# A change to a kernel

A Trainium2 kernel in raw Bass. Each change is traced through the code before it is run; then its result is given, and at the end why.

## The inputs

From the reference program:

~~~python
kernel_name = 'mk_conv_preact_d2_conv_nchw64_342b7c'
~~~

The reference program's inputs, by name, type and shape:

~~~text
x: float32 [16, 64, 224, 224]
L0_conv_weight: float32 [64, 64, 3, 3]
L0_conv_bias: float32 [64]
L0_conv_channel_mask: bool [64]
L0_conv_input_channel_mask: bool [64]
L1_conv_w_1xk: float32 [16, 1, 1, 31]
L1_conv_b_1xk: float32 [16]
L1_conv_w_kx1: float32 [16, 1, 31, 1]
L1_conv_b_kx1: float32 [16]
L1_conv_w1: float32 [64, 64, 1, 1]
L1_conv_b1: float32 [64]
~~~

## The kernel

This version passes the check below.

~~~python
from contextlib import ExitStack
import concourse.bass as bass
from concourse import mybir
F32 = mybir.dt.float32
F16 = mybir.dt.float16
U8 = mybir.dt.uint8
ALU = mybir.AluOpType
ACT = mybir.ActivationFunctionType
AX = mybir.AxisListType
P = 128
PSUM_COLS = 512
def conv_preact_kernel(nc, x, w_co, w_ci, bias0, cmask, imask, k_v, k_h, b_h, b_v, w1t, b1,
                       ident, group_avg, pick, x1_sel, out):
    NI, C, H, W = x.shape
    HH = H // 2
    BL = 4
    CH = HH // BL
    SPLIT = k_v.shape[0]
    K = k_v.shape[1]
    PAD = K // 2
    BAND = HH + PAD
    TW = BAND + PAD
    ZW = W + 2
    RING = 4 * BL
    XS = 7
    SB = 12
    SA0 = 8
    SX = CH - SB
    N = 2 * W
    ZS = 64.0
    BIAS = 256
    WS = 512.0
    SUMS = 16
    PAIRS = SPLIT // 2
    DG = 4
    assert 2 * C == P and H == W and CH % 4 == 0 and CH % XS == 0 and CH % DG == 0 and SB % 4 == 0 and SA0 % 4 == 0
    assert SUMS + PAIRS + 2 < CH - 1 and CH - SB <= 18 and CH - SA0 <= 20
    halves = (slice(0, C), slice(C, P))
    s_dram = nc.dram_tensor("s_x1_split", (SPLIT, H, W), F32, kind="Internal").ap()
    d_dram = nc.dram_tensor("s_dw_out", (SPLIT, H, W), F32, kind="Internal").ap()
    skew = nc.dram_tensor("s_taps", (2 * SPLIT, HH, 2 * P + 1), F32, kind="Internal")
    with ExitStack() as ctx:
        def sb(name, shape, dt=F32):
            return ctx.enter_context(nc.sbuf_tensor(name, shape, dt))
        def sem(name):
            return ctx.enter_context(nc.semaphore(name))
        x1 = sb("x1", [P, HH, W])
        xt = sb("xt", [P, XS, BL, W])
        z32 = sb("z32", [P, 2, BL, W])
        zh = sb("zh", [P, RING, ZW], F16)
        zl = sb("zl", [P, RING, ZW], F16)
        xe = sb("xe", [P, W])
        e32 = sb("e32", [P, W])
        eh = sb("eh", [P, ZW], F16)
        el = sb("el", [P, ZW], F16)
        xs = sb("xs", [P, 2, BL, W])
        gt = sb("gt", [P, 2, BL, W])
        toe = sb("toe", [HH, 2 * SPLIT, TW])
        zt = sb("zt", [HH, 4, 2, W])
        pa = sb("pa", [HH, 4, 2, W])
        work = sb("work", [P, 4, 2, W])
        wt = sb("wt", [P, 2, 9, C], F16)
        w1s = sb("w1s", [P, C])
        w1n = sb("w1n", [P, C])
        gavg = sb("gavg", [P, P])
        ones = sb("ones", [P, P])
        pick_sb = sb("pick_sb", [P, SPLIT])
        sel = sb("sel", [P, 2])
        st1 = sb("st1", [P, 2 * CH, 6])
        st2 = sb("st2", [P, 2 * CH, 6])
        mv = sb("mv", [P, 2, 2])
        v = sb("v", [P, 40])
        bcin = sb("bcin", [P, 2 * SPLIT])
        bc = sb("bc", [P, 2 * SPLIT])
        dbias = sb("dbias", [HH, SPLIT, 2])
        m8 = sb("m8", [P, 2], U8)
        bhv = sb("bhv", [1, 2, SPLIT])
        ps = ctx.enter_context(nc.psum_tensor("ps", [P, 8, PSUM_COLS], F32))
        def col(k):
            return v[:, k:k + 1]
        (B0, B1, SOUT, MINV, MAXV, AMAX, RAMAX, CM, IM, M1, R1, NB1, RS2, SH2, BU, T0, T1,
         PW) = range(18)
        (MU, DM, SQ, VE, R0, NT), (MU2, DM2, SQ2, VE2, R02, NT2) = range(18, 24), range(24, 30)
        GATE, GATE2 = 30, 31
        dt_ = work[0:HH]
        def flat(ap):
            return ap.rearrange("p a b -> p (a b)")
        wco_sb = flat(x1[:, 1:4, :])[:, 0:9 * C]
        wci_sb = flat(x1[:, 4:7, :])[:, 0:9 * C].rearrange("p (t c) -> p t c", c=C)
        wsc = flat(x1[:, 7:10, :])[:, 0:9 * C].rearrange("p (t c) -> p t c", c=C)
        rb = x1[:, 10, 0:C]
        idn = x1[0:C, 11, 0:C]
        dia = x1[0:C, 12, 0:C]
        taps = flat(pa[0:2 * SPLIT, 0])[:, 0:2 * P]
        def vsum(c):
            home = (gt[:], work[:])[c // (SPLIT // 2)]
            return home.rearrange("p a b w -> p (a b) w")[:, c % (SPLIT // 2), :]
        first = [xs[:, 0], xs[:, 1], gt[:, 0], gt[:, 1]]
        params_in, taps_in, taps_out, toe_in = map(sem, ("params_in", "taps_in", "taps_out", "toe_in"))
        prep = sem("prep")
        prep_pe = sem("prep_pe")
        x_in = [sem(f"x_in{k}") for k in range(XS)]
        first_in = [sem(f"first_in{k}") for k in range(4)]
        s_in = [sem(f"s_in{k}") for k in range(4)]
        edge_in = [sem(f"edge_in{h}") for h in range(2)]
        edge_zh = [sem(f"edge_zh{h}") for h in range(2)]
        edge_z32 = [sem(f"edge_z32{h}") for h in range(2)]
        edge_zl = [sem(f"edge_zl{h}") for h in range(2)]
        stat_used = sem("stat_used")
        zh_done, z32_done, zl_done = sem("zh_done"), sem("z32_done"), sem("zl_done")
        conv_top, conv_done, evac_done = sem("conv_top"), sem("conv_done"), sem("evac_done")
        st2_done, saved = sem("st2_done"), sem("saved")
        g1_step, g1_mm, g1_pow = sem("g1_step"), sem("g1_mm"), sem("g1_pow")
        g2_step, g2_mm, g2_pow = sem("g2_step"), sem("g2_mm"), sem("g2_pow")
        zt_in = [sem(f"zt_in{k}") for k in range(4)]
        znorm, va_done = sem("znorm"), sem("va_done")
        pa_done, vb_done, dw_done = sem("pa_done"), sem("vb_done"), sem("dw_done")
        d_out = [sem(f"d_out{k}") for k in range(4)]
        d_in = [sem(f"d_in{k}") for k in range(CH // DG)]
        r_in = [sem(f"r_in{k}") for k in range(4)]
        mix_done = sem("mix_done")
        gelu_done, sum_done = sem("gelu_done"), sem("sum_done")
        o_out = [sem(f"o_out{k}") for k in range(4)]
        CV0, EV0, ZL0 = 3, 7, 2
        G1_STEPS, G1_MMS = 11, 2
        G2_STEPS, G2_MMS = 15, 4
        QS = SPLIT // 4
        XU = CH // XS
        OU = CH // 4
        block = ctx.enter_context(nc.Block())
        def images(eng, phase, between):
            phase(-1, False, True, True)
            with eng.Fori(0, NI - 2) as n:
                between(n, True, True)
                phase(n, True, True, True)
            between(NI - 2, True, False)
            phase(NI - 2, True, True, False)
            between(NI - 1, False, False)
            phase(NI - 1, True, False, False)
        def last(n):
            return isinstance(n, int) and n == NI - 1
        def conv_bank(c):
            return 2 * (c % 2)
        def mix_bank(n, j):
            return 4 + 2 * (j % 2) if last(n) else 4
        def result(j):
            if j % 4 < 2:
                return gt[:, j % 2]
            return work[:, 2 * (j % 2):2 * (j % 2) + 2].rearrange("p a b w -> p (a b) w")
        def early(m):
            return SA0 if isinstance(m, int) and m == 1 else SB
        def stats_home(m, k):
            return first[k % 4 if k < early(m) else k % 2]
        def stats_sem(m, k):
            return s_in[k % 4 if k < early(m) else k % 2]
        def stats_count(m, k):
            e = early(m)
            use = k // 4 if k < e else e // 4 + (k - e) // 2
            b = k % 4 if k < e else k % 2
            if isinstance(m, int) and m == 1:
                return 32 * (use + 1)
            per = SB // 4 + (SX // 2 if b < 2 else 0)
            before = SA0 // 4 + ((CH - SA0) // 2 if b < 2 else 0)
            return 32 * (before + per * (m - 2) + use + 1)
        def ring(c):
            return slice(BL * (c % 4), BL * (c % 4) + BL)
        both = (0, 1)
        def load_stats(eng, m, k, hs):
            e = early(m)
            if k < 4:
                eng.wait_ge(stat_used, m * CH + 3)
            else:
                eng.wait_ge(stat_used, m * CH + k - (4 if k < e + 2 else 2) + 4)
            for h in hs:
                r = HH * h + BL * k
                eng.dma_start(stats_home(m, k)[halves[h]], x[m][:, r:r + BL, :]).then_inc(stats_sem(m, k), 16)
        def load_x(eng, m, c, hs):
            eng.wait_ge(evac_done, m * CH + c + 1)
            for h in hs:
                r = HH * h + BL * c
                eng.dma_start(xt[halves[h], c % XS], x[m][:, r:r + BL, :]).then_inc(x_in[c % XS], 16)
        @block.sync
        def _(sp):
            def store(n, j):
                sp.wait_ge(sum_done, n * CH + j + 2)
                for h, half in enumerate(halves):
                    r = HH * h + BL * j
                    sp.dma_start(out[n][:, r:r + BL, :], result(j)[half]).then_inc(o_out[j % 4], 16)
            def save(m, c, k):
                sp.wait_ge(evac_done, m * CH + c + k + EV0)
                for h in range(2):
                    r = HH * h + BL * c
                    sp.dma_start(s_dram[:, r:r + BL * k, :], x1[C * h:C * h + SPLIT, BL * c:BL * (c + k), :]
                                 ).then_inc(saved, 16)
            def load_edge(m, h):
                sp.wait_ge(edge_z32[h], m)
                r = HH - h
                sp.dma_start(xe[halves[h], :], x[m][:, r, :]).then_inc(edge_in[h], 16)
            def load_first(t, u):
                k = 4 * t + u
                if not (isinstance(t, int) and t == 0):
                    sp.wait_ge(stat_used, k)
                for h, half in enumerate(halves):
                    sp.dma_start(first[u][half], x[0][:, bass.ds(HH * h + k * BL, BL), :]
                                 ).then_inc(first_in[u], 16)
            for u in range(4):
                load_first(0, u)
            for half in halves:
                masks = [m.bitcast(U8).rearrange("a c -> c a") for m in (cmask, imask)]
                for dst, src in ((wco_sb[half], w_co), (wci_sb[half], w_ci), (v[half, B0:B0 + 1], bias0),
                                 (v[half, B1:B1 + 1], b1), (m8[half, 0:1], masks[0]),
                                 (m8[half, 1:2], masks[1])):
                    sp.dma_start(dst, src).then_inc(params_in, 16)
            sp.dma_start(idn, ident).then_inc(params_in, 16)
            sp.dma_start(gavg[:], group_avg).then_inc(params_in, 16)
            sp.dma_start(pick_sb[:], pick).then_inc(params_in, 16)
            sp.dma_start(sel[:], x1_sel).then_inc(params_in, 16)
            sp.dma_start(bhv[:, 0, :], b_h).then_inc(params_in, 16)
            sp.dma_start(bhv[:, 1, :], b_v).then_inc(params_in, 16)
            sp.wait_ge(prep, 1)
            off = HH - 1
            sp.dma_start(taps[0:SPLIT, off:off + K], k_v).then_inc(taps_in, 16)
            sp.dma_start(taps[SPLIT:2 * SPLIT, off:off + K], k_h).then_inc(taps_in, 16)
            for half in halves:
                sp.dma_start(w1s[half, :], w1t).then_inc(taps_in, 16)
            with sp.Fori(1, CH // 4) as t:
                for u in range(4):
                    load_first(t, u)
            load_edge(0, 1)
            for c in range(6):
                load_x(sp, 0, c, both)
            load_edge(0, 0)
            for k in range(SA0 + 1):
                load_stats(sp, 1, k, both)
            def skew_out():
                sp.wait_ge(taps_in, 64)
                sp.dma_start(skew.ap()[:, :, 0:2 * P],
                             taps.rearrange("f (a k) -> f a k", a=1).broadcast_to([2 * SPLIT, HH, 2 * P])
                             ).then_inc(taps_out, 16)
            def toe_back():
                sp.wait_ge(taps_out, 16)
                sp.dma_start(toe[:], bass.AP(skew, off, [[2 * P, HH], [HH * (2 * P + 1), 2 * SPLIT], [1, TW]])
                             ).then_inc(toe_in, 16)
            def phase(n, mix, conv, stats):
                m = n + 1
                ahead = SB if mix else SA0
                for j in range(CH):
                    if mix:
                        store(n, j)
                    if conv:
                        if j + 6 < CH:
                            load_x(sp, m, j + 6, both)
                        elif stats:
                            if j + 6 == CH:
                                load_edge(m + 1, 1)
                            load_x(sp, m + 1, j + 6 - CH, both)
                            if j == CH - 1:
                                load_edge(m + 1, 0)
                    if stats and j + ahead + 1 < CH:
                        load_stats(sp, m + 1, j + ahead + 1, both)
                    if conv and j == CH - 1:
                        save(m, j - 1, 1)
                        save(m, j, 1)
                    elif conv and j and j % 2 == 0:
                        save(m, j - 2, 2)
                    if not mix and j == 1:
                        skew_out()
                    if not mix and j == 3:
                        toe_back()
            def between(n, conv, stats):
                if stats:
                    for k in range(2):
                        load_stats(sp, n + 2, k, both)
                    for u in (0, 1):
                        sp.wait_ge(o_out[u], 1 + 32 * OU * n)
                    for k in range(2, 4):
                        load_stats(sp, n + 2, k, both)
                sp.wait_ge(saved, (n + 1) * 16 * (CH + 2))
                def load_plane(c):
                    sp.dma_start(zt[:, c % 4], s_dram[c:c + 1].rearrange("a (m p) w -> p (a m) w", m=2)
                                 ).then_inc(zt_in[c % 4], 16)
                for c in range(4):
                    load_plane(c)
                for c in range(SPLIT - 4):
                    sp.wait_ge(va_done, n * SPLIT + c + 1)
                    load_plane(c + 4)
                    if stats and c + 4 < SB + 1:
                        load_stats(sp, n + 2, c + 4, both)
            images(sp, phase, between)
            for u in range(4):
                sp.wait_ge(o_out[u], 1 + 32 * OU * NI)
        @block.gpsimd
        def _(pool):
            def power(step, count, ve, r0, done):
                pool.wait_ge(step, count)
                nc.gpsimd.tensor_tensor(col(r0), col(ve), col(PW), ALU.pow).then_inc(done, 1)
            def rest(m, c):
                big = m * CH + c
                pool.wait_ge(conv_top, big + 1)
                pool.wait_ge(zh_done, big + 1)
                pool.wait_ge(z32_done, big + 1)
                nc.gpsimd.tensor_tensor(zl[:, ring(c), 1:W + 1], z32[:, c % 2], zh[:, ring(c), 1:W + 1],
                                        ALU.subtract).then_inc(zl_done, 1)
            power(g1_step, 5, VE, R0, g1_pow)
            rest(0, 0)
            rest(0, 1)
            rest(0, 2)
            def phase(n, mix, conv, stats):
                m = n + 1
                for j in range(CH):
                    if conv and j + 3 < CH:
                        rest(m, j + 3)
                    if stats and j == CH - 4:
                        power(g1_step, G1_STEPS * (n + 2) + 5, VE, R0, g1_pow)
                    if stats and j + 3 >= CH:
                        rest(m + 1, j + 3 - CH)
            def between(n, conv, stats):
                power(g2_step, G2_STEPS * n + 7, VE2, R02, g2_pow)
            images(pool, phase, between)
        @block.scalar
        def _(act):
            def norm(m, c):
                big = m * CH + c
                act.wait_ge(x_in[c % XS], 32 * (XU * m + c // XS + 1))
                act.wait_ge(conv_top, big + 1)
                if c == 0:
                    act.wait_ge(g1_step, G1_STEPS * (m + 1))
                nc.scalar.activation(zh[:, ring(c), 1:W + 1], xt[:, c % XS], ACT.Identity,
                                     bias=col(NB1), scale=col(R1)).then_inc(zh_done, 1)
                act.wait_ge(zl_done, big + 1)
                nc.scalar.activation(z32[:, c % 2], xt[:, c % XS], ACT.Identity,
                                     bias=col(NB1), scale=col(R1)).then_inc(z32_done, 1)
            def norm_edge(m, h):
                half = halves[h]
                act.wait_ge(edge_in[h], 16 * (m + 1))
                act.wait_ge(edge_zl[h], m)
                if h == 0:
                    act.wait_ge(conv_done, m * CH + CV0)
                nc.scalar.activation(eh[half, 1:W + 1], xe[half, :], ACT.Identity,
                                     bias=v[half, NB1:NB1 + 1], scale=v[half, R1:R1 + 1]).then_inc(edge_zh[h], 1)
                nc.scalar.activation(e32[half, :], xe[half, :], ACT.Identity,
                                     bias=v[half, NB1:NB1 + 1], scale=v[half, R1:R1 + 1]).then_inc(edge_z32[h], 1)
            norm(0, 0)
            norm_edge(0, 1)
            norm(0, 1)
            norm(0, 2)
            def load_d(q):
                k = DG * BL
                for h in range(2):
                    r = HH * h + k * q
                    act.dma_start(x1[C * h:C * h + SPLIT, k * q:k * q + k, :], d_dram[:, r:r + k, :]
                                 ).then_inc(d_in[q], 16)
            def restore(n, j):
                act.wait_ge(mix_done, n * CH + j + 1)
                if j >= 4:
                    act.wait_ge(sum_done, n * CH + j - 2)
                for h in range(2):
                    r = HH * h + BL * j
                    act.dma_start(x1[C * h:C * h + SPLIT, BL * j:BL * j + BL, :], s_dram[:, r:r + BL, :]
                                 ).then_inc(r_in[j % 4], 16)
            def phase(n, mix, conv, stats):
                m = n + 1
                def gelu(j):
                    restore(n, j)
                    if stats and j < 2:
                        act.wait_ge(stat_used, (m + 1) * CH + SB + 3)
                    act.wait_ge(o_out[j % 4], 1 + 32 * (OU * n + j // 4))
                    g, b = result(j), mix_bank(n, j)
                    nc.scalar.activation(flat(g[:, 0:2]), ps[:, b, 0:N], ACT.Gelu, bias=col(BU), scale=1.0)
                    for h in range(2):
                        ins = nc.scalar.activation(flat(g[halves[h], 2:4]), ps[halves[1 - h], b + 1, 0:N],
                                                   ACT.Gelu, bias=v[halves[h], BU:BU + 1], scale=1.0)
                    ins.then_inc(gelu_done, 1)
                if mix:
                    gelu(0)
                for j in range(CH):
                    if conv:
                        if j + 3 < CH:
                            norm(m, j + 3)
                        elif stats:
                            norm(m + 1, j + 3 - CH)
                            if j + 3 == CH:
                                norm_edge(m + 1, 1)
                        if j == 4:
                            norm_edge(m, 0)
                    if mix:
                        if j % DG == 0 and j // DG + 2 < CH // DG:
                            load_d(j // DG + 2)
                        if j + 1 < CH:
                            gelu(j + 1)
            def between(n, conv, stats):
                act.wait_ge(g2_step, G2_STEPS * (n + 1))
                def plane_norm(c):
                    act.wait_ge(zt_in[c % 4], 16 * (QS * n + c // 4 + 1))
                    nc.scalar.activation(zt[:, c % 4], zt[:, c % 4], ACT.Identity, bias=bc[0:HH, c + SPLIT:c + SPLIT + 1],
                                         scale=bc[0:HH, c:c + 1]).then_inc(znorm, 1)
                def plane_turn(c):
                    act.wait_ge(va_done, n * SPLIT + c + 1)
                    act.wait_ge(vb_done, n * SPLIT + c + 1)
                    nc.scalar.copy(flat(pa[:, c % 4]), ps[0:HH, 4 + c % 2, 0:N]).then_inc(pa_done, 1)
                def store_plane(c):
                    act.wait_ge(dw_done, n * SPLIT + c + 3)
                    act.dma_start(d_dram[c:c + 1].rearrange("a (m p) w -> p (a m) w", m=2), dt_[:, c % 4]
                                  ).then_inc(d_out[c % 4], 16)
                for c in range(3):
                    plane_norm(c)
                for c in range(SPLIT):
                    plane_turn(c)
                    if c + 3 < SPLIT:
                        plane_norm(c + 3)
                    if c >= 3:
                        store_plane(c - 3)
                for c in range(SPLIT - 3, SPLIT):
                    store_plane(c)
                for u in range(4):
                    act.wait_ge(d_out[u], 1 + (n + 1) * 16 * QS)
                for q in range(2):
                    load_d(q)
            images(act, phase, between)
        @block.tensor
        def _(pe):
            convs, tails, mixes = (pe.alloc_register(name) for name in ("convs", "tails", "mixes"))
            pe.reg_mov(convs, EV0 - 1)
            pe.reg_mov(tails, ZL0 + 2)
            pe.reg_mov(mixes, 1)
            def turn(count, most):
                return pe.snap(count, min_val=0, max_val=most)
            def wait_turn(sem, at, count, step=1):
                pe.wait_ge(sem, at)
                pe.reg_add(count, count, step)
            pe.wait_ge(prep, 8)
            nc.tensor.matmul(ps[:, 7, 0:C], ones[0:C, :], dia, start=True, stop=True).then_inc(prep_pe, 1)
            def group(step, count, mm, out_col, rhs):
                pe.wait_ge(step, count)
                nc.tensor.matmul(ps[:, 7, out_col:out_col + 1], gavg[:], rhs, start=True, stop=True).then_inc(mm, 1)
            def tile_of(h, g):
                return halves[h if g == 0 else 1 - h]
            TILES = ((0, 0), (1, 0), (0, 1), (1, 1))
            def pieces(c, h, g, ky):
                got = []
                for e in range(2):
                    i = BL * c + 2 * g + ky - 1 + e
                    if i in (-1, HH):
                        if (i == -1) == (h == 1):
                            got.append((True, 0, 1, e))
                    elif got and not got[-1][0] and got[-1][1] + 1 == i % RING:
                        got[-1] = (False, got[-1][1], 2, 0)
                    else:
                        got.append((False, i % RING, 1, e))
                return got
            def conv_chunk(m, c):
                big = m * CH + c
                at = turn(convs, NI * CH + EV0)
                pe.wait_ge(zh_done, big + 1)
                pe.wait_ge(zl_done, big + 1 + ZL0)
                if c in (0, CH - 1):
                    pe.wait_ge(edge_zl[c == 0], m + 1)
                wait_turn(evac_done, at, convs)
                terms = ((0, zh, eh), (1, zh, eh), (0, zl, el))
                rows = (1, 0, 2) if c % 4 == 0 else (0, 1, 2)
                late = []
                for q, ky in enumerate(rows):
                    if q == 2 and c < CH - 1:
                        at = turn(tails, NI * CH + ZL0 + 2)
                        pe.wait_ge(zh_done, big + 2)
                        wait_turn(zl_done, at, tails, 2 if c == CH - 2 else 1)
                    for t, (hl, zz, ee) in enumerate(terms):
                        for kx in range(3):
                            for h, g in TILES:
                                for edge, row, nr, e in pieces(c, h, g, ky):
                                    if edge:
                                        late.append((hl, ee, ky, kx, h, g, e))
                                        continue
                                    ins = nc.tensor.matmul(
                                        ps[tile_of(h, g), conv_bank(c) + g, e * W:(e + nr) * W],
                                        wt[halves[h], hl, 3 * ky + kx, :], zz[halves[h], row:row + nr, kx:kx + W],
                                        start=(q == 0 and t == 0 and kx == 0), stop=(q == 2 and t == 2 and kx == 2),
                                        skip_group_check=True)
                    if ky == 0:
                        ins.then_inc(conv_top, 1)
                for hl, ee, ky, kx, h, g, e in late:
                    ins = nc.tensor.matmul(ps[tile_of(h, g), conv_bank(c) + g, e * W:(e + 1) * W],
                                           wt[halves[h], hl, 3 * ky + kx, :], ee[halves[h], kx:kx + W],
                                           start=False, stop=True, skip_group_check=True)
                ins.then_inc(conv_done, 1)
            def mix_chunk(n, j):
                at = turn(mixes, NI * CH + 1)
                pe.wait_ge(d_in[j // DG], 32 * (n + 1))
                if last(n):
                    pe.wait_ge(gelu_done, n * CH + j + (0 if j >= 2 else 1))
                else:
                    wait_turn(gelu_done, at, mixes)
                for h, g in TILES:
                    r = BL * j + 2 * g
                    ins = nc.tensor.matmul(ps[tile_of(h, g), mix_bank(n, j) + g, 0:N], w1n[halves[h], :],
                                           x1[halves[h], r:r + 2, :], start=True, stop=True)
                ins.then_inc(mix_done, 1)
            group(g1_step, 1, g1_mm, 0, mv[:, 0, 0:1])
            group(g1_step, 4, g1_mm, 1, col(VE))
            conv_chunk(0, 0)
            def column_sums(k):
                if k == 0:
                    pe.wait_ge(toe_in, 16)
                if k >= 2:
                    pe.wait_ge(prep, 12 + k - 1)
                for e in range(2):
                    o = ps[0:HH, 4 + k % 2, e * H:(e + 1) * H]
                    nc.tensor.matmul(o[:, 0:BAND], ones[0:HH, 0:HH], toe[:, 2 * k + e, PAD:TW], start=(e == 0),
                                     stop=False, skip_group_check=True)
                    ins = nc.tensor.matmul(o[:, H - BAND:H], ones[0:HH, 0:HH], toe[:, 2 * k + e, 0:BAND],
                                           start=False, stop=(e == 1), skip_group_check=True)
                ins.then_inc(prep_pe, 1)
            def filter_bias(k):
                pe.wait_ge(prep, 12 + k + 1)
                for c in (2 * k, 2 * k + 1):
                    for m in range(2):
                        ins = nc.tensor.matmul(ps[0:HH, 6, BIAS + 2 * c + m:BIAS + 2 * c + m + 1],
                                               vsum(c)[0:1, m * HH:(m + 1) * HH], ones[0:1, 0:1],
                                               start=True, stop=True)
                if k == PAIRS - 1:
                    ins.then_inc(prep_pe, 1)
            def phase(n, mix, conv, stats):
                m = n + 1
                if not mix:
                    conv_chunk(m, 1)
                if mix:
                    for j in range(3):
                        mix_chunk(n, j)
                for j in range(CH):
                    if conv and j + 2 < CH:
                        conv_chunk(m, j + 2)
                    if mix and j + 3 < CH:
                        mix_chunk(n, j + 3)
                    if stats and j == CH - 8:
                        group(g1_step, G1_STEPS * (m + 1) + 1, g1_mm, 0, mv[:, 0, 0:1])
                    if stats and j == CH - 7:
                        group(g1_step, G1_STEPS * (m + 1) + 4, g1_mm, 1, col(VE))
                    if stats and j == CH - 1:
                        conv_chunk(m + 1, 0)
                    if not mix:
                        if SUMS <= j < SUMS + PAIRS:
                            column_sums(j - SUMS)
                        if SUMS + 2 <= j < SUMS + 2 + PAIRS:
                            filter_bias(j - SUMS - 2)
            def between(n, conv, stats):
                if conv:
                    conv_chunk(n + 1, 1)
                group(g2_step, G2_STEPS * n + 2, g2_mm, 2, mv[:, 1, 0:1])
                group(g2_step, G2_STEPS * n + 5, g2_mm, 3, col(VE2))
                pe.wait_ge(g2_step, G2_STEPS * n + 13)
                nc.tensor.matmul(ps[:, 7, 8:8 + 2 * SPLIT], ones[:], bcin[:], start=True, stop=True
                                 ).then_inc(g2_mm, 1)
                for half in halves:
                    ins = nc.tensor.matmul(ps[half, 7, 4:5], w1s[half, :], v[half, SH2:SH2 + 1], start=True, stop=True)
                ins.then_inc(g2_mm, 1)
                def filtered(o, planes, band):
                    for m in range(2):
                        nc.tensor.matmul(o[:, m * H:m * H + BAND], planes[0][:, m * HH:(m + 1) * HH],
                                         band[:, PAD:TW], start=(m == 0), stop=False, skip_group_check=True)
                        ins = nc.tensor.matmul(o[:, m * H + H - BAND:m * H + H], planes[1][:, m * HH:(m + 1) * HH],
                                               band[:, 0:BAND], start=False, stop=(m == 1), skip_group_check=True)
                    return ins
                def vertical(c):
                    pe.wait_ge(znorm, n * SPLIT + c + 1)
                    pe.wait_ge(pa_done, n * SPLIT + c + 3)
                    filtered(ps[0:HH, 4 + c % 2, :], [zt[:, c % 4, k] for k in range(2)], toe[:, c, :]
                             ).then_inc(va_done, 1)
                def horizontal(c):
                    pe.wait_ge(pa_done, n * SPLIT + c + 5)
                    pe.wait_ge(dw_done, n * SPLIT + c + 1)
                    filtered(ps[0:HH, 6 + c % 2, :], [pa[:, c % 4, k] for k in range(2)], toe[:, c + SPLIT, :]
                             ).then_inc(vb_done, 1)
                vertical(0)
                vertical(1)
                for c in range(SPLIT):
                    if c + 2 < SPLIT:
                        vertical(c + 2)
                    horizontal(c)
            images(pe, phase, between)
        @block.vector
        def _(dve):
            dve_ = nc.vector
            def chunk_stats(m, k):
                dve.wait_ge(stats_sem(m, k), stats_count(m, k))
                half_stats(k, stats_home(m, k))
            def half_stats(k, chunk):
                for r in range(2):
                    ins = dve_.bn_stats(st1[:, bass.ds(2 * k + r, 1), :].rearrange("p a s -> p (a s)"),
                                        chunk[:, 2 * r:2 * r + 2, :])
                ins.then_inc(stat_used, 1)
            def first_stats(t):
                for u in range(4):
                    dve.wait_ge(first_in[u], 32 * (t + 1))
                    half_stats(4 * t + u, first[u])
            def step(ins):
                at[0] += 1
                ins.then_inc(prep, 1)
                dve.wait_ge(prep, at[0])
            at = [0]
            ahead = [(stat_used, 3), (zl_done, ZL0), (conv_top, CV0), (conv_done, CV0), (evac_done, EV0), (vb_done, 4), (pa_done, 4),
                     (dw_done, 2), (gelu_done, 1), (sum_done, 1)] + [(q, 1) for q in d_out + o_out]
            for k, (q, start) in enumerate(ahead):
                dve_.memset(bcin[:, k:k + 1], 0.0).then_inc(q, start)
            dve_.memset(ones[:], 1.0)
            dve_.memset(v[:, PW:PW + 1], -0.5)
            for zz in (zh, zl):
                dve_.memset(zz[:], 0.0)
            for ee in (eh, el):
                dve_.memset(ee[:], 0.0)
            step(dve_.memset(taps, 0.0))
            with dve.Fori(0, 2) as t:
                first_stats(t)
            dve.wait_ge(params_in, 16 * 18)
            dve_.tensor_reduce(col(MAXV), wco_sb, AX.X, ALU.max)
            dve_.tensor_copy(v[:, CM:CM + 2], m8[:])
            step(dve_.tensor_reduce(col(MINV), wco_sb, AX.X, ALU.min))
            step(dve_.tensor_scalar(col(MINV), col(MINV), -1.0, 1e-30, ALU.mult, ALU.max))
            step(dve_.tensor_tensor(col(AMAX), col(MAXV), col(MINV), ALU.max))
            dve_.tensor_scalar(col(SOUT), col(AMAX), 1.0 / (WS * ZS), None, ALU.mult)
            step(dve_.reciprocal(col(RAMAX), col(AMAX)))
            step(dve_.tensor_scalar(col(RAMAX), col(RAMAX), col(CM), WS, ALU.mult, ALU.mult))
            dve_.tensor_scalar(col(B0), col(B0), col(CM), None, ALU.mult)
            step(dve_.tensor_scalar(dia, idn, v[0:C, RAMAX:RAMAX + 1], None, ALU.mult))
            first_stats(2)
            step(dve_.tensor_scalar(wsc, wci_sb, col(IM), None, ALU.mult))
            dve.wait_ge(prep_pe, 1)
            step(dve_.tensor_copy(rb, ps[:, 7, 0:C]))
            step(dve_.tensor_tensor(wsc, wsc, rb.rearrange("p (a c) -> p a c", a=1).broadcast_to([P, 9, C]), ALU.mult))
            first_stats(3)
            step(dve_.tensor_copy(wt[:, 0], wsc))
            step(dve_.tensor_tensor(wt[:, 1], wsc, wt[:, 0], ALU.subtract))
            assert at[0] == 12, at
            first_stats(4)
            first_stats(5)
            first_stats(6)
            def spread(link, mm, count, src, b, mu, dm, sq, ve):
                dve.wait_ge(mm, count)
                dve_.tensor_copy(col(mu), ps[:, 7, b:b + 1])
                link(dve_.tensor_tensor(col(dm), src[:, 0:1], ps[:, 7, b:b + 1], ALU.subtract))
                link(dve_.tensor_tensor(col(sq), col(dm), col(dm), ALU.mult))
                return dve_.tensor_tensor(col(ve), src[:, 1:2], col(sq), ALU.add)
            def newton(link, ve, r0, nt):
                link(dve_.tensor_tensor(col(nt), col(r0), col(r0), ALU.mult))
                link(dve_.tensor_tensor(col(nt), col(nt), col(ve), ALU.mult))
                link(dve_.tensor_scalar(col(nt), col(nt), -0.5, 1.5, ALU.mult, ALU.add))
                link(dve_.tensor_tensor(col(r0), col(r0), col(nt), ALU.mult))
            def gn1(m, stage):
                base = G1_STEPS * m
                done = [(0, 1, 4, 5, 9)[stage]]
                def link(ins):
                    done[0] += 1
                    ins.then_inc(g1_step, 1)
                    dve.wait_ge(g1_step, base + done[0])
                if stage == 0:
                    dve.wait_ge(stat_used, 3 + (m + 1) * CH)
                    dve_.memset(col(GATE), 0.0)
                    dve_.bn_aggr(mv[:, 0, :], st1[:]).then_inc(g1_step, 1)
                elif stage == 1:
                    spread(link, g1_mm, G1_MMS * m + 1, mv[:, 0, :], 0, MU, DM, SQ, VE).then_inc(g1_step, 1)
                    dve.wait_ge(g1_step, base + 4)
                elif stage == 2:
                    dve.wait_ge(g1_mm, G1_MMS * m + 2)
                    link(dve_.tensor_scalar(col(VE), ps[:, 7, 1:2], 1e-5, None, ALU.add))
                elif stage == 3:
                    dve.wait_ge(g1_pow, m + 1)
                    newton(link, VE, R0, NT)
                else:
                    dve.wait_ge(z32_done, m * CH)
                    dve_.tensor_copy(col(M1), col(MU))
                    link(dve_.tensor_scalar(col(R1), col(R0), ZS, None, ALU.mult))
                    link(dve_.scalar_tensor_tensor(col(NB1), col(MU), -1.0, col(R1), ALU.mult, ALU.mult))
                    assert done[0] == G1_STEPS
            def rest_edge(m, h):
                half = halves[h]
                dve.wait_ge(edge_zh[h], m + 1)
                dve.wait_ge(edge_z32[h], m + 1)
                dve_.tensor_tensor(el[half, 1:W + 1], e32[half, :], eh[half, 1:W + 1], ALU.subtract
                                   ).then_inc(edge_zl[h], 1)
            for stage in range(5):
                gn1(0, stage)
            rest_edge(0, 1)
            for k in range(SA0):
                chunk_stats(1, k)
            def phase(n, mix, conv, stats):
                m = n + 1
                ahead = SB if mix else SA0
                def add(j):
                    dve.wait_ge(gelu_done, n * CH + j + 2)
                    dve.wait_ge(r_in[j % 4], 32 * (OU * n + j // 4 + 1))
                    dve_.scalar_tensor_tensor(result(j), result(j), col(B0), x1[:, BL * j:BL * j + BL, :],
                                              ALU.add, ALU.add).then_inc(sum_done, 1)
                def conv_out(j):
                    if mix:
                        dve.wait_ge(sum_done, n * CH + j + 2)
                    dve.wait_ge(conv_done, m * CH + j + 1 + CV0)
                    b, r = conv_bank(j), BL * j
                    dve_.scalar_tensor_tensor(flat(x1[:, r:r + 2, :]), ps[:, b, 0:N], col(SOUT),
                                              flat(xt[:, j % XS, 0:2, :]), ALU.mult, ALU.add)
                    for h, half in enumerate(halves):
                        ins = dve_.scalar_tensor_tensor(flat(x1[half, r + 2:r + 4, :]), ps[halves[1 - h], b + 1, 0:N],
                                                        v[half, SOUT:SOUT + 1], flat(xt[half, j % XS, 2:4, :]),
                                                        ALU.mult, ALU.add)
                    ins.then_inc(evac_done, 1)
                def x1_stats(j):
                    dve.wait_ge(evac_done, m * CH + j + 1 + EV0)
                    for r in range(2):
                        ins = dve_.bn_stats(st2[:, 2 * j + r, :], x1[:, BL * j + 2 * r:BL * j + 2 * r + 2, :])
                    if j == CH - 1:
                        ins.then_inc(st2_done, 1)
                if mix:
                    add(0)
                for j in range(CH):
                    if conv:
                        conv_out(j)
                        x1_stats(j)
                        if stats and j + 3 == CH:
                            rest_edge(m + 1, 1)
                        if j == 4:
                            rest_edge(m, 0)
                    if mix and j + 1 < CH:
                        add(j + 1)
                    if stats and j + ahead < CH:
                        chunk_stats(m + 1, j + ahead)
                    if stats:
                        at = {CH - 8: [0], CH - 7: [1], CH - 6: [2], CH - 4: [3, 4]}
                        for stage in at.get(j, []):
                            gn1(m + 1, stage)
                    if not mix:
                        k = j - SUMS - 1
                        if 0 <= k < PAIRS:
                            dve.wait_ge(prep_pe, 2 + k)
                            for e in range(2):
                                c = 2 * k + e
                                ins = dve_.tensor_scalar(vsum(c)[0:1], ps[0:1, 4 + k % 2, e * H:(e + 1) * H],
                                                         bhv[:, 0, c:c + 1], bhv[:, 1, c:c + 1], ALU.mult, ALU.add)
                            ins.then_inc(prep, 1)
                        if k == PAIRS + 1:
                            dve.wait_ge(prep_pe, 2 + PAIRS)
                            dve_.tensor_copy(dbias[:].rearrange("p c m -> p (c m)"), ps[0:HH, 6, BIAS:BIAS + 2 * SPLIT])
            def between(n, conv, stats):
                base = G2_STEPS * n
                done = [0]
                def link(ins):
                    done[0] += 1
                    ins.then_inc(g2_step, 1)
                    dve.wait_ge(g2_step, base + done[0])
                dve.wait_ge(st2_done, n + 1)
                dve_.memset(col(GATE2), 0.0)
                link(dve_.bn_aggr(mv[:, 1, :], st2[:]))
                link(dve_.tensor_tensor(mv[:, 1, 0:1], mv[:, 1, 0:1], col(B0), ALU.add))
                link(spread(link, g2_mm, G2_MMS * n + 1, mv[:, 1, :], 2, MU2, DM2, SQ2, VE2))
                link(dve_.tensor_tensor(col(T0), col(B0), col(MU2), ALU.subtract))
                dve.wait_ge(g2_mm, G2_MMS * n + 2)
                link(dve_.tensor_scalar(col(VE2), ps[:, 7, 3:4], 1e-5, None, ALU.add))
                dve.wait_ge(g2_pow, n + 1)
                newton(link, VE2, R02, NT2)
                link(dve_.tensor_tensor(col(T1), col(T0), col(R02), ALU.mult))
                dve_.tensor_scalar(bcin[:, 0:SPLIT], pick_sb[:], col(R02), None, ALU.mult)
                dve_.tensor_scalar(bcin[:, SPLIT:2 * SPLIT], pick_sb[:], col(T1), None, ALU.mult)
                dve_.tensor_tensor(col(SH2), col(T1), sel[:, 1:2], ALU.mult)
                link(dve_.scalar_tensor_tensor(col(RS2), col(R02), sel[:, 1:2], sel[:, 0:1], ALU.mult, ALU.add))
                link(dve_.tensor_scalar(w1n[:], w1s[:], col(RS2), None, ALU.mult))
                dve.wait_ge(g2_mm, G2_MMS * n + 4)
                dve_.tensor_tensor(col(BU), ps[:, 7, 4:5], col(B1), ALU.add)
                dve_.tensor_copy(bc[:], ps[:, 7, 8:8 + 2 * SPLIT]).then_inc(g2_step, 1)
                assert done[0] + 1 == G2_STEPS, done
                def plane_out(c):
                    dve.wait_ge(vb_done, n * SPLIT + c + 5)
                    dve.wait_ge(d_out[c % 4], 1 + 16 * (QS * n + c // 4))
                    bias = dbias[:, c, :].rearrange("p (m a) -> p m a", a=1)
                    dve_.tensor_tensor(dt_[:, c % 4], ps[0:HH, 6 + c % 2, 0:N].rearrange("p (m w) -> p m w", m=2),
                                       bias.broadcast_to([HH, 2, W]), ALU.add).then_inc(dw_done, 1)
                if stats:
                    for k in range(4):
                        chunk_stats(n + 2, k)
                for u in (2, 3):
                    dve.wait_ge(o_out[u], 1 + 32 * OU * n)
                for c in range(SPLIT):
                    plane_out(c)
                    if stats and c + 4 < SB:
                        chunk_stats(n + 2, c + 4)
            images(dve, phase, between)
def kernel(**inputs):
    import numpy as _np
    import concourse.bacc as _bacc
    from concourse.bass_utils import run_bass_kernel_spmd as _run
    x = _np.ascontiguousarray(inputs["x"])
    w = _np.asarray(inputs["L0_conv_weight"])
    C = w.shape[0]
    split, taps = inputs["L1_conv_w_1xk"].shape[0], inputs["L1_conv_w_1xk"].shape[3]
    ch = _np.arange(2 * C) % C
    sel = (ch < split)
    arrays = {
        "x": x,
        "w_co": w.reshape(C, -1),
        "w_ci": w.transpose(1, 2, 3, 0).reshape(C, -1, C),
        "bias0": inputs["L0_conv_bias"].reshape(C, 1),
        "cmask": _np.asarray(inputs["L0_conv_channel_mask"]).view(_np.int32).reshape(1, -1),
        "imask": _np.asarray(inputs["L0_conv_input_channel_mask"]).view(_np.int32).reshape(1, -1),
        "k_v": inputs["L1_conv_w_kx1"].reshape(split, taps)[:, ::-1],
        "k_h": inputs["L1_conv_w_1xk"].reshape(split, taps)[:, ::-1],
        "b_h": inputs["L1_conv_b_1xk"].reshape(1, split),
        "b_v": inputs["L1_conv_b_kx1"].reshape(1, split),
        "w1t": inputs["L1_conv_w1"].reshape(C, C).T,
        "b1": inputs["L1_conv_b1"].reshape(C, 1),
        "ident": _np.eye(C, dtype=_np.float32),
        "group_avg": (0.25 * (ch[:, None] // 2 == ch[None, :] // 2)).astype(_np.float32),
        "pick": _np.eye(2 * C, split, dtype=_np.float32),
        "x1_sel": _np.stack([sel, ~sel], 1).astype(_np.float32),
    }
    arrays = {k: _np.ascontiguousarray(a) for k, a in arrays.items()}
    nc = _bacc.Bacc("TRN2", target_bir_lowering=False, num_devices=1)
    args = [nc.dram_tensor(f"in_{k}", a.shape, mybir.dt.from_np(a.dtype), kind="ExternalInput").ap()
            for k, a in arrays.items()]
    args.append(nc.dram_tensor("out_y", x.shape, F32, kind="ExternalOutput").ap())
    conv_preact_kernel(nc, *args)
    r = _run(nc, [{f"in_{k}": a for k, a in arrays.items()}], core_ids=[0])
    return r.results[0]["out_y"]
~~~

## The check

Each version is built for the chip and then run in the instruction-level simulator with its race detector on. The run must end, and the outputs must be finite and agree with the reference within bounds. A version can fail by a data race, a semaphore race, a deadlock, NaN or inf, wrong values, a read of memory that it has not written, or a refusal by the build. The simulator fills memory that was never written with NaN and refuses most reads of bytes that still belong to an earlier tile.

## Change 1, to the kernel above

~~~diff
--- before.py
+++ after.py
@@ -192,6 +192,20 @@
                     r = HH * h + BL * c
                     sp.dma_start(s_dram[:, r:r + BL * k, :], x1[C * h:C * h + SPLIT, BL * c:BL * (c + k), :]
                                  ).then_inc(saved, 16)
+            def load_d(q):
+                k = DG * BL
+                for h in range(2):
+                    r = HH * h + k * q
+                    sp.dma_start(x1[C * h:C * h + SPLIT, k * q:k * q + k, :], d_dram[:, r:r + k, :]
+                                 ).then_inc(d_in[q], 16)
+            def restore(n, j):
+                sp.wait_ge(mix_done, n * CH + j + 1)
+                if j >= 4:
+                    sp.wait_ge(sum_done, n * CH + j - 2)
+                for h in range(2):
+                    r = HH * h + BL * j
+                    sp.dma_start(x1[C * h:C * h + SPLIT, BL * j:BL * j + BL, :], s_dram[:, r:r + BL, :]
+                                 ).then_inc(r_in[j % 4], 16)
             def load_edge(m, h):
                 sp.wait_ge(edge_z32[h], m)
                 r = HH - h
@@ -244,16 +258,23 @@
             def phase(n, mix, conv, stats):
                 m = n + 1
                 ahead = SB if mix else SA0
+                if mix:
+                    for j in range(2):
+                        restore(n, j)
                 for j in range(CH):
+                    if mix and j + 2 < CH:
+                        restore(n, j + 2)
                     if mix:
                         store(n, j)
+                        if j % DG == 0 and j // DG + 2 < CH // DG:
+                            load_d(j // DG + 2)
                     if conv:
                         if j + 6 < CH:
-                            load_x(sp, m, j + 6, both)
+                            load_x(sp, m, j + 6, (0,))
                         elif stats:
                             if j + 6 == CH:
                                 load_edge(m + 1, 1)
-                            load_x(sp, m + 1, j + 6 - CH, both)
+                            load_x(sp, m + 1, j + 6 - CH, (0,))
                             if j == CH - 1:
                                 load_edge(m + 1, 0)
                     if stats and j + ahead + 1 < CH:
@@ -286,6 +307,10 @@
                     load_plane(c + 4)
                     if stats and c + 4 < SB + 1:
                         load_stats(sp, n + 2, c + 4, both)
+                for u in range(4):
+                    sp.wait_ge(d_out[u], 1 + (n + 1) * 16 * QS)
+                for q in range(2):
+                    load_d(q)
             images(sp, phase, between)
             for u in range(4):
                 sp.wait_ge(o_out[u], 1 + 32 * OU * NI)
@@ -344,24 +369,9 @@
             norm_edge(0, 1)
             norm(0, 1)
             norm(0, 2)
-            def load_d(q):
-                k = DG * BL
-                for h in range(2):
-                    r = HH * h + k * q
-                    act.dma_start(x1[C * h:C * h + SPLIT, k * q:k * q + k, :], d_dram[:, r:r + k, :]
-                                 ).then_inc(d_in[q], 16)
-            def restore(n, j):
-                act.wait_ge(mix_done, n * CH + j + 1)
-                if j >= 4:
-                    act.wait_ge(sum_done, n * CH + j - 2)
-                for h in range(2):
-                    r = HH * h + BL * j
-                    act.dma_start(x1[C * h:C * h + SPLIT, BL * j:BL * j + BL, :], s_dram[:, r:r + BL, :]
-                                 ).then_inc(r_in[j % 4], 16)
             def phase(n, mix, conv, stats):
                 m = n + 1
                 def gelu(j):
-                    restore(n, j)
                     if stats and j < 2:
                         act.wait_ge(stat_used, (m + 1) * CH + SB + 3)
                     act.wait_ge(o_out[j % 4], 1 + 32 * (OU * n + j // 4))
@@ -383,9 +393,11 @@
                                 norm_edge(m + 1, 1)
                         if j == 4:
                             norm_edge(m, 0)
+                    if conv and j + 6 < CH:
+                        load_x(act, m, j + 6, (1,))
+                    elif conv and stats:
+                        load_x(act, m + 1, j + 6 - CH, (1,))
                     if mix:
-                        if j % DG == 0 and j // DG + 2 < CH // DG:
-                            load_d(j // DG + 2)
                         if j + 1 < CH:
                             gelu(j + 1)
             def between(n, conv, stats):
@@ -412,10 +424,6 @@
                         store_plane(c - 3)
                 for c in range(SPLIT - 3, SPLIT):
                     store_plane(c)
-                for u in range(4):
-                    act.wait_ge(d_out[u], 1 + (n + 1) * 16 * QS)
-                for q in range(2):
-                    load_d(q)
             images(act, phase, between)
         @block.tensor
         def _(pe):
~~~

### Trace

1. Hunks in order.
 - sync, new helpers: `load_d(q)` writes `x1` split rows from `d_dram`, increments `d_in[q]`. `restore(n, j)` waits `mix_done` and `sum_done`, writes `x1` split rows from `s_dram`, increments `r_in[j % 4]`.
 - sync `phase`: `restore` for j = 0, 1 ahead of the loop, then `restore(n, j + 2)` before `store(n, j)`; `load_d(j // DG + 2)` after it; `load_x` takes half `(0,)` only.
 - sync `between`: waits on `d_out[0..3]`, then `load_d(0)` and `load_d(1)`.
 - scalar: both helpers go, and `gelu` loses `restore(n, j)`.
 - scalar `phase`: new `load_x(act, ..., (1,))` after the norms; `load_d` goes.
 - scalar `between`: the `d_out` waits and two `load_d` calls go.

2. Sizes. `CH % XS == 0`, `CH % 4 == 0` and `N = 2 * W` within a 512-column bank fit W = 224: HH = 112, CH = 28, OU = 7, XU = 4. The later steps use these.

3. Does the split `load_x` mix counts on `x_in[c % 7]`? Each queue adds 16 per chunk, and `norm` waits for `32 * (XU * m + c // XS + 1)`. Both queues wait `evac_done >= m * CH + c + 1`. With EV0 = 7, chunk 7 of image 0 needs 8, so one evacuation, chunk 0. That evacuation follows conv 0, which follows norm 0, which waited for all 32 of slot 0. No increment for chunk 7 can stand in for a missing half of chunk 0. For c = 20 the count 21 means 14 evacuations, through chunk 13, again the slot's previous user. Chunks 0..5 of image 0 still use `both` on sync, and phase(-1) starts at c = 6, so each chunk has exactly two halves. Across images, c = 0 of m = 1 needs 29, chunk 21 of m = 0, the former user of slot 0. The slot is also free of its last reader, the evacuation. Closed by the `evac_done` wait on each queue.

4. Can `load_x` on scalar stall its own queue? In iteration j it waits for evacuation j - 1. `conv_out(j - 1)` needs `sum_done` for add j - 1, which needs gelu j - 1, issued in scalar iteration j - 2, and restore j - 1, issued earlier on sync. Conv j - 1 needs in its tail norm j, issued three iterations back. At j = 27 of a stats phase, c = 5 of the next image needs evacuation 26. Each requirement lies earlier on its queue, so no cycle arises.

5. Does sync stall? `restore(n, j + 2)` needs mix j + 2, which in the looping images waits `gelu_done` for gelu j + 1. Gelu j + 1 is in scalar iteration j, behind evacuation j - 1 and norm j + 3. The sync half for chunk j + 3 was issued in sync iteration j - 3. PE reaches mix j + 2 after conv j + 1, whose bank needs evacuation j - 1. That evacuation needs restore j - 1, already issued. `sum_done >= n * CH + j` at restore j + 2, started at 1, needs add j - 2. No cycle here either.

6. Is `load_d` still ordered after the plane stores? Sync now waits `d_out[u] >= 1 + (n + 1) * 16 * QS` before q = 0 and q = 1, and later q follow in program order. The `saved` wait at the top of `between` also precedes them, so the save read is complete. The DMA issue follows the full counts, which is what the Trainium skill's page "DMA: Bandwidth & Descriptors" asks for. `mix_chunk` still waits `d_in[j // DG] >= 32 * (n + 1)`. This move holds.

7. Does `restore` still follow the matmul that reads the same `x1` rows? `sp.wait_ge(mix_done, n * CH + j + 1)` went with it, and the `add` on vector waits `r_in`. The rows are safe. The wait left scalar, however, so what else relied on it there?

8. `gelu(j)` before the change ran `act.wait_ge(mix_done, n * CH + j + 1)` through `restore`, then read `ps[:, b, 0:N]` and bank b + 1. After the change its waits are: `stat_used` for j < 2 in stats phases, and `o_out[j % 4] >= 1 + 32 * (OU * n + j // 4)`. Neither names the mix. `stat_used` comes from `bn_stats` on vector, and `o_out` from stores of result j - 4.

9. First trip, n = 0, j = 0. `o_out[0]` is seeded to 1, and the wait is for 1. In a stats phase `stat_used` counts are raised by `chunk_stats` in vector's `between`, without any mix. Scalar arrives from `store_plane(SPLIT - 1)`, whose `dw_done` shows that the last plane was filtered. Scalar then reads banks 4 and 5. Meanwhile PE must wait in `mix_chunk(0, 0)` for `d_in[0]`, a DMA that sync issues only after all `d_out` counts. So nothing holds the gelu behind the matmul; it is likely to come first and read the old plane results.

10. Could an indirect path order later trips? Before gelu 1, scalar runs norm(m, 3) and `load_x(act, m, 6, (1,))`. The latter needs `evac_done` m * 28 + 7, met by the previous image. norm(m, 3) waits `conv_top` of conv 0, which PE issued before mix 0. No wait implies mix 1 done. In the middle, j = 12: gelu 13 follows norm 15 (conv 12's top) and evacuation 11. Evacuation 11 implies add 11, hence restore 11 and mix 11, but not mix 13. In the last image there is neither conv nor `load_x`; gelu(j) has `o_out` alone, through the store of result j - 4, so mix j is again unordered.

11. The reverse direction: `mix_chunk` waits `gelu_done`, but gelu's increment no longer means that mix j was read. PE matmul 0 needs only the seed 1 in `gelu_done`, so it can write bank 4 while gelu 0 reads it. The Trainium skill's PSUM page states that a TensorE write and a ScalarE read in one bank and quadrant at once raise a collision.

12. Ranking. The splits and DMA moves close; waits remain satisfiable, so a hang is not forecast. The lost `mix_done` wait leaves ScalarE's PSUM read and TensorE's write with no order in either direction from the first gelu of image 0. Wrong values would follow too, but a race detector should meet the unordered pair first.

Verdict before the run: it fails with a data race (chance of passing: 3 in 100).

### Result

The version read memory that it had not written, or went out of bounds.

~~~text
RuntimeError: Attempt to read data for psum tensor ps (id: 1) accessed memory that's partially uninitialized
~~~

## Trying a fix

Steps 8 to 10 found this fault: `gelu(j)` lost its `mix_done` wait. In the message, `ps` is the PSUM tensor holding `mix_bank`; "partially uninitialized" fits bank 4, where earlier sums and planes wrote only 0:112 of 128 partitions. ScalarE needs that wait itself.

~~~diff
--- before.py
+++ after.py
@@ -373,4 +373,5 @@
                 m = n + 1
                 def gelu(j):
+                    act.wait_ge(mix_done, n * CH + j + 1)
                     if stats and j < 2:
                         act.wait_ge(stat_used, (m + 1) * CH + SB + 3)
~~~

The wait places each PSUM read after its matmul, and makes `gelu_done` again imply that mix j ended. Through `d_in` and sync's `d_out` waits it also protects `work` from early gelu writes. Mix j needs only earlier gelus and loads that sync issued before, so no cycle is found. The remaining risk is an unseen semaphore or queue-order fault in the split `load_x` or the moved `restore`, which the early stop could have hidden. Chance of passing: 92 in 100.

The patched version passed the check.

The run confirms that one wait on scalar is enough for this check; the patched version was not run on a chip. The patch cures the fault and gives up no part of the change: the moved `load_d` and `restore` and the split `load_x` all stay. It adds no order that the kernel before the change lacked between mix and gelu. The code shows no other place to mend.

## Why change 1 failed

The rule is that a read must be ordered after the write that fills its bytes. The message says that the memory read was partially uninitialized; the missing order comes from the code. Before the change, `act.wait_ge(mix_done, n * CH + j + 1)` inside `restore(n, j)` protected each gelu, though it stood there for a DMA.

On a chip, the gelu would take stale PSUM data, and the Trainium skill's PSUM page says that an overlapping TensorE write and ScalarE read of one bank and quadrant collide.

The trace in hindsight. Step 9 found the right early read but said it would "read the old plane results" without comparing partition ranges. `vertical` writes `ps[0:HH, 4 + c % 2, :]`, while the gelu reads `ps[:, b, 0:N]`. Step 2 had already set HH = 112, so the gap of 16 partitions was computable before the run. Nothing but `column_sums` and `vertical` writes bank 4 or 5 before the first mix: conv uses banks 0 to 3, `filter_bias` 6 and `group` 7.

Step 12 then assumed that "a race detector should meet the unordered pair first". At the first gelu the matmul had likely not run, so the unwritten bytes were met before any pair. The unordered pair of steps 8 to 11 is real, from the same missing wait, but no run shows a report of it; the patched version does not have it. The counts in steps 3 to 6 hold on recount.

To carry over. When a helper that contains a wait moves to another queue, list what else on the old queue relied on that wait. For a read that it lets run early, compare its partitions and columns with those that earlier instructions wrote in those banks: a wider first read can meet unwritten memory before a race is reported.
